# Pre-norm graph transformer layer: graph attention, self-attention and feed-forward

A Trainium2 kernel in raw Bass, and a series of changes to it. Each change is traced through the code, then its result is given.

The kernel runs a graph transformer layer on two samples at a time, with sample 1 half a layer out of step with sample 0. `arrange` turns a graph of steps with costs and predecessors into one list, and every engine issues its own steps in the order of that list. The tensor engine writes four PSUM banks per sample (`BA` to `BD`); the scalar engine takes the high part of a result that is multiplied again, and the vector engine or GpSimd takes the remainder as the low part. Semaphores counted by `gat`, `row` and `of` order the engines at run time. The step graph must therefore put every step behind the steps that its semaphore waits need.

## The inputs

The reference program's inputs, by name, type and shape:

~~~text
x: float32 [32, 256, 256]
adj: int32 [256, 256]
L0_gnn_W: float32 [256, 512]
L0_gnn_b: float32 [256]
L1_gnn_W: float32 [256, 256]
L1_gnn_a_src: float32 [256]
L1_gnn_a_dst: float32 [256]
L2_gnn_Wq: float32 [256, 256]
L2_gnn_bq: float32 [256]
L2_gnn_Wk: float32 [256, 256]
L2_gnn_bk: float32 [256]
L2_gnn_Wv: float32 [256, 256]
L2_gnn_bv: float32 [256]
L2_gnn_Wo: float32 [256, 256]
L2_gnn_bo: float32 [256]
L3_gnn_W_heads: float32 [4, 256, 256]
L3_gnn_a_heads: float32 [4, 512]
L3_gnn_W_out: float32 [1024, 256]
L3_gnn_a_out: float32 [512]
L3_gnn_w1: float32 [256, 256]
L3_gnn_b1: float32 [256]
L3_gnn_w2: float32 [256, 256]
L3_gnn_b2: float32 [256]
L3_gnn_ln_gamma: float32 [256]
L3_gnn_ln_beta: float32 [256]
~~~

## The kernel

This version passes the check below. Parts that the changes do not touch are left out, as marked.

~~~python
import concourse.bass as bass
from concourse import mybir
from contextlib import ExitStack
def adj_preln_kernel(nc, x, adj, adj_t, L0_W_t, L0_b, L1_W, L1_a_src, L1_a_dst,
                     Wq_t, bq, Wk_t, bk, Wv_t, bv, Wo_t, bo,
                     W_heads, a_heads, W_out, a_out, w1, b1, w2, b2, gamma, beta, out):
    F32, F32R = mybir.dt.float32, mybir.dt.float32r
    F16, BF16, I32 = mybir.dt.float16, mybir.dt.bfloat16, mybir.dt.int32
    ALU, ACT, AX = mybir.AluOpType, mybir.ActivationFunctionType, mybir.AxisListType
    B, N, D = x.shape
    P = 128
    C = N // P
    assert N == D == 2 * P and B % 2 == 0
    HQ = 8
    DH = D // HQ
    HG = W_heads.shape[0]
    SCALE = float(DH) ** -0.5
    BIG = 1.0e30
    EPS = 1e-5
    SLOPE = [0.2] + [0.01] * (HG + 1)
    GOUT = HG + 1
    WC = D + 2
    VC = 3 * DH + 1
    S2 = (0, 1)
    BANK = 512
    PARTS = ((0, 0), (0, 1), (1, 0))
    ROUNDS = 2
    LOOPS = B // (2 * ROUNDS)
    assert LOOPS * 2 * ROUNDS == B
    ctx = ExitStack()
    with ctx:
        def sb(name, shape, dt=F32):
            return ctx.enter_context(nc.sbuf_tensor(name, shape, dt))
        def sem(name):
            return ctx.enter_context(nc.semaphore(name))
# ... lines 36 to 67 left out
        def per(name, shape, dt=F32):
            return [sb(f"{name}_{s}", shape, dt) for s in S2]
# ... lines 70 to 98 left out
        ps = [ctx.enter_context(nc.psum_tensor(f"ps{s}", [P, 4 * BANK], F32)) for s in S2]
        BA, BB, BC, BD = range(4)
        def bank(s, k, n=N):
            return ps[s][:, k * BANK:k * BANK + 2 * n].rearrange("p (c n) -> p c n", c=2)
        def wh_banks(s):
            return ps[s][:, 0:2 * BANK].rearrange("p (c n) -> p c n", c=2)
        def bank16(s, k):
            return ps[s][:, k * BANK:(k + 1) * BANK].bitcast(F16).rearrange("p (t c n) -> p t c n", t=2, c=C)
        def f(t):
            return t.bitcast(F32)
        def wh_parts(s, g):
            return whs[s][(g - 1) % HG if g else 0]
# ... lines 111 to 113 left out
        def layer1_or_head(g):
            return w1g[:] if g == 0 else wh[:, :, C * (g - 1):C * g, :]
        def as_heads(t):
            return t[:].rearrange("p c (h d) -> p c h d", h=HQ)
        def v_part(s, k):
            return v3[s][:, :, :, k * DH:(k + 1) * DH]
        def l2_logits(s, h):
            return (tb, e1)[h % 2][s]
        def l2_probs(s, h):
            return (pr, e2)[h % 2][s]
# ... lines 124 to 126 left out
        NST = len(lent)
# ... lines 128 to 138 left out
        NU = len(units)
# ... lines 140 to 147 left out
        def column(v):
            return v.rearrange("(c p) -> p c", p=P)
# ... lines 150 to 162 left out
        with nc.Block() as block:
            @block.sync
            def _(sp):
                def load(n):
                    if NST - 5 <= n < NST:
                        sp.wait_ge(adjacency_made, 1)
                    if n >= NST:
                        is_plain = units[n - NST][2] is None
                        sp.wait_ge(split_lo[is_plain],
                                   sum((g is None) == is_plain for _, _, g in units[:n - NST + 1]))
                    sp.dma_start(stage[n], units[n][0]).then_inc(staged[n // 2], 16)
                sp.sem_inc(stored[0], 16)
                sp.dma_start(adj_i.bitcast(I32), adj.rearrange("(c p) n -> p c n", p=P)).then_inc(adj_in, 16)
                sp.dma_start(adjt_i.bitcast(I32), adj_t.rearrange("(c p) n -> p c n", p=P)).then_inc(adj_in, 16)
                for n in range(4):
                    load(n)
                for k, (a, b) in enumerate(avecs):
                    sp.dma_start(avec[k][:, 0, :], bcast(a)).then_inc(vectors_in, 16)
                    sp.dma_start(avec[k][:, 1, :], bcast(b)).then_inc(vectors_in, 16)
                sp.dma_start(degb[:, 0, :], bcast(L0_b)).then_inc(vectors_in, 16)
                sp.dma_start(bo_nan[:, 0, :], bcast(bo)).then_inc(vectors_in, 16)
                for n in range(4, NST - 5):
                    load(n)
                for dst, v in ((bv_b, bv), (b2_b, b2), (gamma_b, gamma), (beta_b, beta)):
                    sp.dma_start(dst[:], bcast(v)).then_inc(small, 16)
                for dst, v in ((bq_c, bq), (bk_c, bk), (b1_c, b1)):
                    with nc.allow_non_contiguous_dma(reason="bias columns, once"):
                        sp.dma_start(dst[:], column(v)).then_inc(small, 16)
                for s in S2:
                    sp.dma_start(xin[s][:], x[s].rearrange("(c p) d -> p c d", p=P)).then_inc(first_x, 16)
                sp.dma_start(xs[1][:], x[1].rearrange("(c p) d -> p c d", p=P)).then_inc(first_x, 16)
                for n in range(NST - 5, NU):
                    load(n)
                sp.wait_ge(small, 16 * 7)
                sp.wait_ge(first_x, 16 * 3)
            @block.gpsimd
            def _(pool):
                pool.memset(ident[:], 0.0).then_inc(pooled, 1)
                pool.memset(pow_half[:], -0.5).then_inc(pooled, 1)
                for s in S2:
                    pool.memset(v3[s][:], 1.0).then_inc(pooled, 1)
                pool.wait_ge(pooled, 4)
                pool.affine_select(out=ident[:], in_=ident[:], compare_op=ALU.not_equal, fill=1.0, base=0,
                                   pattern=[[-1, P]], channel_multiplier=1).then_inc(pooled, 1)
                pool.wait_ge(pooled, 5)
                pool.tensor_copy(ident16[:], ident[:]).then_inc(pooled, 1)
                for n, (_, dst, g) in enumerate(units):
                    if g is None:
                        pool.wait_ge(split_hi, n + 1)
                        pool.tensor_tensor(dst[:, 1], stage[n], f(dst[:, 0]), ALU.subtract)\
                            .then_inc(split_lo[True], 1)
            @block.scalar
            def _(act):
                for n, (_, dst, _) in enumerate(units):
                    act.wait_ge(staged[n // 2], all_staged(n))
                    act.activation(dst[:, 0, :, 0:D], stage[n], ACT.Copy).then_inc(split_hi, 1)
            @block.vector
            def _(dve):
# ... lines 221 to 238 left out
                dve.sem_inc(adjacency_made, 1)
                dve.wait_ge(vectors_in, 16 * (2 * len(avecs) + 2))
                for c in reversed(range(C)):
                    dve.tensor_scalar(degb[:, c, :], degb[:, 0, :], deg[:, c:c + 1], None, ALU.mult)
# ... lines 243 to 260 left out
        TE, SC, VE, PO = range(4)
        HOP = ((0.0, 0.2, 0.2, 0.2), (0.22, 0.15, 0.15, 0.17), (0.25, 0.13, 0.13, 0.16), (0.16, 0.07, 0.06, 0.1))
        def product(a, name, k, cost, early, late):
            a(name + "_hi_part", k, TE, cost * 2 / 3, *early)
            a(name, k, TE, cost / 3, (name + "_hi_part", k), late)
        def norm_chain(a, n, t, src):
            a("stats", n, VE, 0.66, src)
            a("aggr", n, VE, 0.17, ("stats", n))
            a("var", n, VE, 0.08, ("aggr", n))
            a("inv_std", n, PO, 0.63, ("var", n))
            a("rows", n, VE, 0.47, ("inv_std", n))
            transposed(a, t, ("rows", n))
        def transposed(a, t, src):
            a("rows_T", t, TE, 0.43, src)
            a("rows_hi", t, SC, 0.48, ("rows_T", t))
            a("rows_lo", t, VE, 0.6, ("rows_hi", t))
        def graph_attention(a, g, src):
            if g == GOUT:
                a("cols", g, VE, 0.07, ("join", HG))
                a("spread", g, TE, 0.45, ("cols", g), ("tmin", g - 1), ("probs_lo", g - 1))
            else:
                hi = ("rows_hi", src[1])
                product(a, "spread", g, 0.65, (hi, ("tmin", g - 1), ("probs_lo", g - 2)), src)
                product(a, "wh", g, 1.3, (hi, ("wh_lo", g - 1)), src)
                a("cols", g, VE, 0.07, ("wh", g))
            a("wh_hi", g, SC, 0.48, ("cols", g), ("attend", g - HG))
            a("wh_lo", g, VE, 0.6, ("wh_hi", g))
            a("tmin", g, VE, 0.69, ("spread", g), *(("exps", 2 * g - 2 + c) for c in range(C)))
            a("top", g, VE, 0.08, ("tmin", g), ("cols", g))
            a("leaky_top", g, VE, 0.08, ("top", g))
            a("biases", g, VE, 0.16, ("leaky_top", g))
            for c in range(C):
                a("exps", C * g + c, SC, 0.8, ("biases", g), ("larger", C * g + c - C))
                a("larger", C * g + c, VE, 0.34, ("exps", C * g + c), ("probs_T", g - 1))
            a("inv_sum", g, VE, 0.08, *(("larger", C * g + c) for c in range(C)))
            if g:
                a("scale", g, SC, 0.8, ("inv_sum", g))
            a("probs_T", g, TE, 0.43, ("scale", g) if g else ("larger", C - 1),
              ("elu", g - 1) if g == GOUT else ("tmin", g + 1) if 1 <= g < HG else ("rows_lo", 4))
            a("probs_hi", g, SC, 0.48, ("probs_T", g), ("attend", g - 1))
            a("probs_lo", g, VE, 0.6, ("probs_hi", g))
            product(a, "attend", g, 1.3, (("probs_hi", g), ("wh_lo", g), ("elu", g - 1)), ("probs_lo", g))
            if g:
                a("elu_relu", g, SC, 0.48, ("attend", g), ("elu", g - 1))
                a("elu_exp", g, SC, 0.52, ("elu_relu", g))
                a("elu", g, VE, 0.6, ("elu_exp", g), ("hid_lo", g - 1))
            if 1 <= g <= HG:
                a("hid_hi", g, SC, 0.52, ("elu", g), ("join", g - 2))
                a("hid_lo", g, *((VE, 0.6) if g == HG else (PO, 1.23)), ("hid_hi", g))
                product(a, "join", g, 1.3, (("hid_hi", g), ("wh_lo", HG)), ("hid_lo", g))
        def front(a):
            a("x_deg", 0, PO, 1.23)
            norm_chain(a, 0, 0, None)
            product(a, "mj", 0, 1.3, (("rows_hi", 0),), ("rows_lo", 0))
            a("mi", 0, TE, 1.3, ("rows_lo", 0))
            a("mj_hi", 0, SC, 0.48, ("mj", 0))
            a("mj_lo", 0, VE, 0.6, ("mj_hi", 0))
            a("x_mi", 0, VE, 0.79, ("mi", 0), ("x_deg", 0))
            product(a, "amj", 0, 1.3, (("mj_hi", 0),), ("mj_lo", 0))
            a("x1", 0, VE, 0.6, ("amj", 0), ("x_mi", 0))
            norm_chain(a, 1, 1, ("x1", 0))
            graph_attention(a, 0, ("rows_lo", 1))
            a("x2", 0, VE, 0.79, ("attend", 0), ("inv_sum", 0))
            norm_chain(a, 2, 2, ("x2", 0))
            product(a, "q", 0, 1.3, (("rows_hi", 2),), ("rows_lo", 2))
            product(a, "k", 0, 1.3, (("q_hi_part", 0),), ("q", 0))
            a("v", 0, TE, 1.3, ("k", 0))
            a("q_full", 0, VE, 0.78, ("q", 0))
            a("q_hi", 0, SC, 0.52, ("q_full", 0))
            a("q_lo", 0, PO, 1.23, ("q_hi", 0))
            a("k_full", 0, SC, 0.72, ("k", 0))
            a("k_hi", 0, SC, 0.52, ("k_full", 0))
            a("k_lo", 0, VE, 0.6, ("k_hi", 0))
            a("v_full", 0, VE, 0.67, ("v", 0))
            a("v_a", 0, SC, 0.52, ("v_full", 0))
            a("v_r", 0, PO, 1.11, ("v_a", 0))
            a("v_b", 0, SC, 0.52, ("v_r", 0))
            a("v_c", 0, PO, 1.11, ("v_b", 0))
            for h in range(HQ):
                a("scores", h, TE, 0.66, ("q_lo", 0), ("k_lo", 0), ("smin", h - 2))
                a("smin", h, VE, 0.69, ("scores", h), ("s_exp", h - 2), ("v_r", 0) if h == 1 else None)
                a("s_exp", h, SC, 0.8, ("smin", h), ("p_lo", h - 2), ("v_c", 0) if h == 1 else None)
                a("p_hi", h, SC, 0.52, ("s_exp", h), ("p_T", h - 2))
                a("p_lo", h, PO, 1.11, ("p_hi", h))
                a("p_T", h, TE, 0.45, ("p_lo", h), ("p_copy", h - 1) if h else ("v_full", 0))
                a("p_copy", h, VE, 0.6, ("p_T", h), ("values", h - 1))
                a("values", h, TE, 0.34, ("p_copy", h), ("v_c", 0), ("gather", h // 2 - 1) if h % 2 == 0 else ("values", h - 1))
                if h % 2:
                    a("gather", h // 2, VE, 0.53, ("values", h), ("normal", h // 2 - 1))
                    a("normal", h // 2, VE, 0.25, ("gather", h // 2))
            a("x_bo", 0, PO, 1.23, ("rows", 2), ("v_c", 0))
            transposed(a, TR_CTX, ("normal", HQ // 2 - 1))
            product(a, "wo", 0, 1.3, (("rows_hi", TR_CTX),), ("rows_lo", TR_CTX))
            a("x3", 0, VE, 0.6, ("wo", 0), ("x_bo", 0))
# ... lines 355 to 374 left out
        def arrange(chains):
            def hop(p, st):
                return 0.0 if p["step"][0] == st["step"][0] else HOP[p["engine"]][st["engine"]]
            todo = []
            for s, halves_of in chains:
                known, before = {}, None
                for n, half in enumerate(halves_of):
                    names, u = {}, n // 2
                    def a(name, k, engine, cost, *after):
                        todo.append(dict(step=(name, s, k, u), engine=engine, cost=cost, rest=0.0, at=None,
                                         after=after + ((name, k - 1),), before=before if len(names) < 2 else None))
                        names[(name, k)] = todo[-1]
                    half(a)
                    known.update(names)
                    for st in names.values():
                        st["after"] = [known[p] for p in st["after"] if p in known] \
                            + ([st["before"]] if st["before"] else [])
                    if half is back:
                        known, before = {}, names[("final", 0)]
            for st in reversed(todo):
                st["rest"] += st["cost"]
                for p in st["after"]:
                    p["rest"] = max(p["rest"], st["rest"] + hop(p, st))
            free, order = [0.0] * 4, []
            while todo:
                best = None
# ... lines 401 to 411 left out
            return order
        GRAIN = 0.4
        def of(u, k, n):
            return u * n + k + 1
        def nth(s, k, front_n, n, u):
            return of(u, k if s == 0 else (k - front_n) % n, n)
        TR_CTX, TR_OUT = 3, 5
        def rows_bank(t):
            return BD if t in (1, 4, TR_OUT) else BC
        def probs_bank(g):
            return BC if 1 <= g <= HG else BD
        LN_TR = (0, 1, 2, 4)
        def row(s, t, u):
            return nth(s, t, 4, 6, u)
        def norm(s, n, u):
            return nth(s, n, 3, 5, u)
        def gat(s, g, u):
            return nth(s, g, 1, HG + 2, u)
        def gat_chunk(s, g, c, u):
            return C * (gat(s, g, u) - 1) + c + 1
# ... lines 432 to 458 left out
        def run_steps(block, order, i):
            @block.sync
            def _(sp):
                if i is None:
                    sp.wait_ge(x_final[1], 1)
                    sp.dma_start(out_rows(B - 1), xs[1][:]).then_inc(stored[1], 16)
                    return
                for u in range(ROUNDS):
                    first = sp.snap((i * ROUNDS + u) * 2)
                    for s in S2:
                        nxt = sp.snap(((i * ROUNDS + u) * 2 + 2 + s) % B)
                        sp.wait_ge(rows_ready[s], row(s, 0, u))
                        sp.wait_ge(deg_ready[s], u + 1)
                        sp.dma_start(xin[s][:], x[nxt].rearrange("(c p) d -> p c d", p=P)).then_inc(loaded[s], 16)
                        o = 1 - s
                        sp.wait_ge(x_final[o], u + 1)
                        if o == 0:
                            sp.dma_start(out_rows(first), xs[0][:]).then_inc(stored[0], 16)
                        else:
                            before = sp.snap(((i * ROUNDS + u) * 2 + B - 1) % B)
                            sp.dma_start(out_rows(before), xs[1][:]).then_inc(stored[1], 16)
                for s in S2:
                    sp.wait_ge(loaded[s], 16 * ROUNDS)
            @block.gpsimd
            def _(pool):
# ... lines 484 to 496 left out
                def value_rest(s, _, u):
                    pool.wait_ge(v_a[s], u + 1)
                    pool.tensor_tensor(e2[s][:], e1[s][:], v_part(s, 0), ALU.subtract).then_inc(v_r[s], 1)
                def value_third(s, _, u):
                    pool.wait_ge(v_b[s], u + 1)
# ... lines 502 to 506 left out
                def low_of_probs(s, h, u):
                    pool.wait_ge(p_hi[s], of(u, h, HQ))
                    pool.tensor_tensor(p16[s][h % 2][:, 1], l2_probs(s, h)[:], p16[s][h % 2][:, 0],
                                       ALU.subtract).then_inc(p_lo[s], 1)
                def x_beta(s, _, u):
                    pool.wait_ge(rows_ready[s], row(s, 4, u))
# ... lines 513 to 515 left out
                def low_of_hidden(s, g, u):
                    if g == HG:
                        return
                    pool.wait_ge(hid_hi[s], of(u, g - 1, HG))
                    pool.tensor_tensor(hid_part(s, 1, g), fu[s][:], f(hid_part(s, 0, g)),
                                       ALU.subtract).then_inc(hid_lo[s], 1)
                def out_b2(s, _, u):
                    pool.wait_ge(rows_T[s], row(s, TR_OUT, u))
                    for c in range(C):
                        last = pool.tensor_tensor(fu[s][:, c, :], fu[s][:, c, :], b2_b[:], ALU.add)
                    last.then_inc(ob_ready[s], 1)
                program = dict(inv_std=inverse_std, x_deg=x_deg, q_lo=low_of_q, v_r=value_rest, v_c=value_third, x_bo=x_bo, p_lo=low_of_probs, x_beta=x_beta, hid_lo=low_of_hidden, out_b2=out_b2)
                for name, s, k, u in order:
                    if name in program:
                        program[name](s, k, u)
            @block.scalar
            def _(act):
                def high_of_rows(s, t, u):
                    act.wait_ge(rows_T[s], row(s, t, u))
                    act.activation(hT[s][:, 0], bank(s, rows_bank(t)),
                                   ACT.Relu if t in LN_TR else ACT.Copy).then_inc(rows_hi[s], 1)
                def high_of_mj(s, _, u):
                    act.wait_ge(mj_done[s], u + 1)
                    act.activation(whs[s][1][:, 0], bank(s, BA), ACT.Copy).then_inc(mj_hi[s], 1)
                def high_of_weights(s, g, u):
                    act.wait_ge(cols_read[s], gat(s, g, u))
                    act.activation(wh_parts(s, g)[:, 0], wh_banks(s)[:, :, 0:D], ACT.Copy).then_inc(wh_hi[s], 1)
                def exps(s, k, u):
                    g, c = k // C, k % C
                    act.wait_ge(bias_ready[s], gat(s, g, u))
                    if g >= 2:
                        act.wait_ge(larger_done[s], gat_chunk(s, g - 1, c, u))
                    act.activation(e1[s][:, c, :], tb[s][:, c, :], ACT.Exp,
                                   bias=bias1[g % 2][s][:, c:c + 1], scale=-1.0)
                    act.activation(e2[s][:, c, :], tb[s][:, c, :], ACT.Exp,
                                   bias=bias2[g % 2][s][:, c:c + 1], scale=-SLOPE[g]).then_inc(exp_done[s], 1)
                def scale(s, g, u):
                    act.wait_ge(sum_ready[s], nth(s, g - 1, 0, HG + 1, u))
                    for c in range(C):
                        last = act.activation(pr[s][:, c, :], pr[s][:, c, :], ACT.Copy,
                                              scale=rs[g % 2][s][:, c:c + 1])
                    last.then_inc(prob_ready[s], 1)
                def high_of_attention(s, g, u):
                    act.wait_ge(pT_done[s], gat(s, g, u))
                    if g >= 2:
                        act.wait_ge(pv_done[s], gat(s, g - 1, u))
                    act.activation(pT[s][:, 0], bank(s, probs_bank(g)), ACT.Copy).then_inc(pT_hi[s], 1)
                def relu_of_negated(s, g, u):
                    act.wait_ge(pv_done[s], gat(s, g, u))
                    if g >= 2:
                        act.wait_ge(elu_done[s], of(u, g - 2, HG))
                    act.activation(rb[s][:], bank(s, BD if g < GOUT else BC), ACT.Relu, scale=-1.0)\
                        .then_inc(elu_relu[s], 1)
                def elu_exponential(s, g, u):
                    act.wait_ge(elu_relu[s], of(u, g - 1, GOUT))
                    act.activation(rb[s][:], rb[s][:], ACT.Exp, scale=-1.0).then_inc(elu_exp[s], 1)
                def high_of_q(s, _, u):
                    act.wait_ge(q_full[s], u + 1)
                    act.activation(hid[s][:, 0, 0:C, :], fu[s][:], ACT.Copy).then_inc(q_hi[s], 1)
                def whole_k(s, _, u):
                    act.wait_ge(qkv_done[s], of(u, 1, 3))
# ... lines 577 to 579 left out
                def high_of_k(s, _, u):
                    act.wait_ge(k_full[s], C * (u + 1))
                    act.activation(hid[s][:, 0, C:2 * C, :], rb[s][:], ACT.Copy).then_inc(k_hi[s], 1)
                def value_first(s, _, u):
                    act.wait_ge(v_full[s], u + 1)
                    act.activation(v_part(s, 0), as_heads(e1[s]), ACT.Copy).then_inc(v_a[s], 1)
                def value_second(s, _, u):
                    act.wait_ge(v_r[s], u + 1)
                    act.activation(v_part(s, 1), as_heads(e2[s]), ACT.Copy).then_inc(v_b[s], 1)
                def softmax_exp(s, h, u):
                    act.wait_ge(min_ready[s], of(u, h, HQ))
# ... lines 591 to 598 left out
                def high_of_probs(s, h, u):
                    act.wait_ge(p_done[s], of(u, h, HQ))
                    if h >= 2:
                        act.wait_ge(p16_done[s], of(u, h - 2, HQ))
                    act.activation(p16[s][h % 2][:, 0], l2_probs(s, h)[:], ACT.Copy).then_inc(p_hi[s], 1)
                def high_of_hidden(s, g, u):
                    act.wait_ge(elu_done[s], of(u, g - 1, HG))
                    if g > 2:
                        act.wait_ge(joined[s], of(u, g - 3, HG))
                    act.activation(hid_part(s, 0, g), fu[s][:], ACT.Copy).then_inc(hid_hi[s], 1)
                def whole_ffn(s, _, u):
                    act.wait_ge(f1_done[s], u + 1)
# ... lines 611 to 613 left out
                def high_of_ffn(s, _, u):
                    act.wait_ge(f1_full[s], C * (u + 1))
                    act.activation(hid[s][:, 0, 0:C, :], rb[s][:], ACT.Copy).then_inc(f1_hi[s], 1)
                program = dict(rows_hi=high_of_rows, mj_hi=high_of_mj, wh_hi=high_of_weights, exps=exps, scale=scale,
                               probs_hi=high_of_attention, elu_relu=relu_of_negated, elu_exp=elu_exponential,
# ... lines 619 to 625 left out
            def _(pe):
                LEFT_FRESH = {False: ((0, 0), (0, 1)), True: ((1, 0),), None: PARTS}
                RIGHT_FRESH = {False: ((0, 0), (1, 0)), True: ((0, 1),), None: PARTS}
                def product(dst, lhs, rhs, terms, passes, low, opens=True, closes=True):
                    n = 0
                    for t in range(terms):
                        for a, b in passes[low]:
                            n += 1
                            last = pe.matmul(dst, lhs(a, t), rhs(b, t), start=(not low and opens and n == 1),
                                             stop=(low is not False and closes
                                                   and n == terms * len(passes[low])))
                    return last
                def blk(k):
                    return slice(k * P, (k + 1) * P)
                def one_bank(c, low):
                    return (low is None or c == 0), (low is None or c == C - 1)
# ... lines 642 to 661 left out
                def layer0_neighbours(s, _, u, low):
# ... lines 663 to 665 left out
                    else:
                        pe.wait_ge(rows_lo[s], row(s, 0, u))
                        rows_from(s, BA, w0[:, :, C:2 * C, :], low).then_inc(mj_done[s], 1)
                def layer0_own(s, _, u):
                    pe.wait_ge(rows_lo[s], row(s, 0, u))
                    rows_from(s, BB, w0[:, :, 0:C, :], None).then_inc(mi_done[s], 1)
                def layer0_sum(s, _, u, low):
                    if not low:
# ... lines 674 to 682 left out
                def attention_weights(s, g, u, low):
                    if not low:
                        pe.wait_ge(rows_hi[s], row(s, 4 if g else 1, u))
                        if g >= 2:
                            pe.wait_ge(wh_lo[s], gat(s, g - 1, u))
                    else:
                        pe.wait_ge(rows_lo[s], row(s, 4 if g else 1, u))
                    w = layer1_or_head(g)
                    for c in range(C):
# ... lines 692 to 695 left out
                def join_head(s, g, u, low):
                    if not low:
                        pe.wait_ge(hid_hi[s], of(u, g - 1, HG))
                        if g == 1:
                            pe.wait_ge(wh_lo[s], gat(s, HG, u))
                    else:
                        pe.wait_ge(hid_lo[s], of(u, g - 1, HG))
                    for c in range(C):
                        n = 0
# ... lines 705 to 707 left out
                                last = pe.matmul(wh_banks(s)[:, c, 0:WC], hid_part(s, a, g)[:, t, blk(c)],
                                                 wout[:, b, C * (g - 1) + t, :],
                                                 start=(g == 1 and not low and n == 1),
                                                 stop=(g == HG and low and n == C))
                    if low:
                        last.then_inc(joined[s], 1)
                def spread_targets(s, g, u, low):
                    if g >= 2 and not low:
                        pe.wait_ge(tmin_done[s], gat(s, g - 1, u))
                    if g >= 3 and not low:
                        pe.wait_ge(pT_lo[s], gat(s, g - 2, u))
                    if not low:
                        pe.wait_ge(rows_hi[s], row(s, 4 if g else 1, u))
                    else:
                        pe.wait_ge(rows_lo[s], row(s, 4 if g else 1, u))
                    w = layer1_or_head(g)
                    last = product(bank(s, BC)[:, 0, :], lambda a, t: w[:, a, t, D + 1:WC].broadcast_to([P, P]),
                                   lambda b, t: hT[s][:, b, t, :], C, RIGHT_FRESH, low)
                    if low:
                        last.then_inc(dbc_done[s], 1)
                def spread_output_targets(s, g, u):
                    pe.wait_ge(pT_lo[s], gat(s, g - 1, u))
                    pe.wait_ge(cols_read[s], gat(s, g, u))
                    for c in range(C):
                        last = pe.matmul(bank(s, BC)[:, 0, blk(c)], cols[g][s][:, c, 1:2].broadcast_to([P, P]),
                                         ident[:], start=True, stop=True)
                    last.then_inc(dbc_done[s], 1)
                def transpose_attention(s, g, u):
                    if g:
                        pe.wait_ge(prob_ready[s], nth(s, g - 1, 0, HG + 1, u))
                    else:
                        pe.wait_ge(larger_done[s], gat_chunk(s, 0, C - 1, u))
                    if g == GOUT:
                        pe.wait_ge(elu_done[s], of(u, g - 2, HG))
                    elif 1 <= g < HG:
                        pe.wait_ge(tmin_done[s], gat(s, g + 1, u))
                    for jc in range(C):
                        for c in range(C):
                            last = pe.transpose(bank(s, probs_bank(g))[:, jc, blk(c)], pr[s][:, c, blk(jc)], ident[:])
                    last.then_inc(pT_done[s], 1)
                def attend(s, g, u, low):
                    if not low:
                        pe.wait_ge(pT_hi[s], gat(s, g, u))
                        pe.wait_ge(wh_lo[s], gat(s, g, u))
                        if 2 <= g <= HG:
                            pe.wait_ge(elu_done[s], of(u, g - 2, HG))
                    else:
                        pe.wait_ge(pT_lo[s], gat(s, g, u))
                    w = wh_parts(s, g)
                    for c in range(C):
                        if 1 <= g <= HG:
                            last = product(bank(s, BD)[:, c, :], lambda a, t: w[:, a, t, blk(c)],
                                           lambda b, t: pT[s][:, b, t, :], C, RIGHT_FRESH, low,
                                           *one_bank(c, low))
                            continue
                        last = product(bank(s, BC)[:, c, :], lambda a, t: pT[s][:, a, t, blk(c)],
                                       lambda b, t: w[:, b, t, :], C, LEFT_FRESH, low,
                                       *one_bank(c, low))
                    if low:
                        last.then_inc(pv_done[s], 1)
                def query(s, _, u, low):
                    if not low:
                        pe.wait_ge(rows_hi[s], row(s, 2, u))
                        columns_from(s, BA, wq, low)
                    else:
                        pe.wait_ge(rows_lo[s], row(s, 2, u))
                        columns_from(s, BA, wq, low).then_inc(qkv_done[s], 1)
                def key(s, _, u, low):
                    last = columns_from(s, BB, wk, low)
                    if low:
                        last.then_inc(qkv_done[s], 1)
                def value(s, _, u):
                    rows_from(s, BC, wv, None).then_inc(qkv_done[s], 1)
                def scores(s, h, u):
                    if h == 0:
# ... lines 783 to 792 left out
                def transpose_probs(s, h, u):
# ... lines 794 to 803 left out
                    last.then_inc(p16_done[s], 1)
                def values(s, h, u):
                    pe.wait_ge(pT16_ready[s], of(u, h, HQ))
                    if h == 0:
                        pe.wait_ge(v_c[s], u + 1)
                    if h % 2 == 0 and h:
                        pe.wait_ge(o_used[s], of(u, h // 2 - 1, HQ // 2))
                    for c in range(C):
                        at0 = BD * BANK + ((h % 2) * C + c) * VC
                        for n, (part, kc) in enumerate(((0, 0), (0, 1), (1, 0), (1, 1))):
                            last = pe.matmul(ps[s][:, at0:at0 + VC], pT16[s][:, part, kc, blk(c)],
                                             v3[s][:, kc, h, :], start=(n == 0), stop=(n == 2 * C - 1))
                    last.then_inc(o_done[s], 1)
                def context_out(s, _, u, low):
                    if not low:
                        pe.wait_ge(rows_hi[s], row(s, TR_CTX, u))
                        rows_from(s, BA, wo, low)
                    else:
                        pe.wait_ge(rows_lo[s], row(s, TR_CTX, u))
                        rows_from(s, BA, wo, low).then_inc(wo_done[s], 1)
                def ffn_in(s, _, u, low):
                    if not low:
                        pe.wait_ge(rows_hi[s], row(s, TR_OUT, u))
                        columns_from(s, BA, wf1, low)
                    else:
                        pe.wait_ge(rows_lo[s], row(s, TR_OUT, u))
                        columns_from(s, BA, wf1, low).then_inc(f1_done[s], 1)
                def ffn_out(s, _, u, low):
# ... lines 832 to 834 left out
                        pe.wait_ge(f1_lo[s], u + 1)
                    for c in range(C):
                        last = product(bank(s, BB)[:, c, :], lambda a, t: hid[s][:, a, t, blk(c)],
                                       lambda b, t: wf2[:, b, t, :], C, LEFT_FRESH, low,
                                       *one_bank(c, low))
                    if low:
                        last.then_inc(f2_done[s], 1)
                program = dict(rows_T=transpose_rows, mi=layer0_own, probs_T=transpose_attention, v=value,
                               scores=scores, p_T=transpose_probs, values=values)
                in_two = dict(mj=layer0_neighbours, amj=layer0_sum, wh=attention_weights, join=join_head,
                              spread=spread_targets, attend=attend, q=query, k=key, wo=context_out,
                              ffn1=ffn_in, ffn2=ffn_out)
                for name, s, k, u in order:
                    if name in program:
                        program[name](s, k, u)
                    elif (name, k) == ("spread", GOUT):
                        spread_output_targets(s, k, u)
                    elif name in in_two:
                        in_two[name](s, k, u, True)
                    elif name.removesuffix("_hi_part") in in_two:
                        in_two[name.removesuffix("_hi_part")](s, k, u, False)
            @block.vector
            def _(dve):
                marks = {}
                count = [0]
                def mark(ins, key):
                    count[0] += 1
                    ins.then_inc(vstep, 1)
                    marks[key] = count[0]
                def after(key):
                    if key in marks:
                        dve.wait_ge(vstep, marks[key])
                def norm_src(s, n):
                    return xin[s] if n == 0 else e1[s] if n == 4 else xs[s]
# ... lines 869 to 880 left out
                def variance(s, n, u):
                    after(("aggr", s))
                    dve.tensor_scalar(ve[s][:], mv[s][:, :, 1], EPS, None, ALU.add).then_inc(var_ready[s], 1)
                def norm_rows(s, n, u):
                    dve.wait_ge(rstd_ready[s], norm(s, n, u))
# ... lines 886 to 889 left out
                def low_of_rows(s, t, u):
# ... lines 891 to 896 left out
                    else:
                        ins = dve.tensor_tensor(dst, src, hi, ALU.subtract)
                    ins.then_inc(rows_lo[s], 1)
                def low_of_mj(s, _, u):
                    dve.wait_ge(mj_hi[s], u + 1)
# ... lines 902 to 926 left out
                def low_of_weights(s, g, u):
                    dve.wait_ge(wh_hi[s], gat(s, g, u))
                    dve.tensor_tensor(wh_parts(s, g)[:, 1], wh_banks(s)[:, :, 0:D],
                                      f(wh_parts(s, g)[:, 0]), ALU.subtract).then_inc(wh_lo[s], 1)
                def masked_minimum(s, g, u):
                    m = maskp if g == 0 else mask3p
                    dve.wait_ge(dbc_done[s], gat(s, g, u))
                    if g >= 2:
                        dve.wait_ge(exp_done[s], gat_chunk(s, g - 1, C - 1, u))
                    for c in range(C):
                        last = dve.tensor_tensor_reduce(
                            out=tb[s][:, c, :], in0=bank(s, BC)[:, 0, :], in1=m[:, c, :], scale=1.0,
                            scalar=3.0e38, op0=ALU.add, op1=ALU.min, accum_out=dmin[s][:, c:c + 1])
                    last.then_inc(tmin_done[s], 1)
                def top_logit(s, g, u):
                    dve.wait_ge(tmin_done[s], gat(s, g, u))
                    dve.wait_ge(cols_read[s], gat(s, g, u))
                    mark(dve.tensor_tensor(zz[s][:], cols[g][s][:, :, 0], dmin[s][:], ALU.subtract), ("zz", s))
                def leaky_top(s, g, u):
# ... lines 946 to 948 left out
                def exp_biases(s, g, u):
# ... lines 950 to 952 left out
                    dve.scalar_tensor_tensor(out=bias2[g % 2][s][:], in0=src, scalar=SLOPE[g], in1=mm[s][:],
                                             op0=ALU.mult, op1=ALU.subtract).then_inc(bias_ready[s], 1)
                def larger_branch(s, k, u):
                    g, c = k // C, k % C
                    dve.wait_ge(exp_done[s], gat_chunk(s, g, c, u))
                    if g >= 2:
                        dve.wait_ge(pT_done[s], gat(s, g - 1, u))
                    dve.scalar_tensor_tensor(out=pr[s][:, c, :], in0=e1[s][:, c, :], scalar=1.0,
                                             in1=e2[s][:, c, :], op0=ALU.mult, op1=ALU.max,
# ... lines 962 to 970 left out
                def x_plus_attention(s, _, u):
                    dve.wait_ge(pv_done[s], gat(s, 0, u))
                    after(("x", s))
                    after(("rs", s))
                    for c in range(C):
                        last = dve.scalar_tensor_tensor(out=xs[s][:, c, :], in0=bank(s, BC)[:, c, :],
                                                        scalar=rs[0][s][:, c:c + 1], in1=xs[s][:, c, :],
                                                        op0=ALU.mult, op1=ALU.add)
                    mark(last, ("x", s))
                def low_of_attention(s, g, u):
                    dve.wait_ge(pT_hi[s], gat(s, g, u))
                    dve.tensor_tensor(pT[s][:, 1], bank(s, probs_bank(g)), f(pT[s][:, 0]), ALU.subtract)\
                        .then_inc(pT_lo[s], 1)
                def elu(s, g, u):
                    dve.wait_ge(elu_exp[s], of(u, g - 1, GOUT))
                    if g >= 2:
                        dve.wait_ge(hid_lo[s], of(u, g - 2, HG))
                    dve.scalar_tensor_tensor(out=fu[s][:], in0=rb[s][:], scalar=-1.0,
                                             in1=bank(s, BD if g < GOUT else BC), op0=ALU.add, op1=ALU.max)\
                        .then_inc(elu_done[s] if g < GOUT else rows_ready[s], 1)
                def low_of_last_head(s, g, u):
                    if g < HG:
                        return
                    dve.wait_ge(hid_hi[s], of(u, g - 1, HG))
                    dve.tensor_tensor(hid_part(s, 1, g), fu[s][:], f(hid_part(s, 0, g)), ALU.subtract)\
                        .then_inc(hid_lo[s], 1)
                def low_of_k(s, _, u):
                    dve.wait_ge(k_hi[s], u + 1)
                    dve.tensor_tensor(hid[s][:, 1, C:2 * C, :], rb[s][:], f(hid[s][:, 0, C:2 * C, :]),
                                      ALU.subtract).then_inc(k_lo[s], 1)
                def whole_q(s, _, u):
                    dve.wait_ge(qkv_done[s], of(u, 0, 3))
# ... lines 1003 to 1023 left out
                def copy_probs(s, h, u):
                    dve.wait_ge(p16_done[s], of(u, h, HQ))
                    if h:
                        dve.wait_ge(o_done[s], of(u, h - 1, HQ))
                    dve.tensor_copy(pT16[s][:], bank16(s, BC)).then_inc(pT16_ready[s], 1)
                def two_heads(s, p):
                    return fu[s][:, :, 2 * p * DH:(2 * p + 2) * DH].rearrange("p c (h d) -> p h c d", h=2)
# ... lines 1031 to 1096 left out
            def _(sp):
                sp.wait_ge(stored[0], 16 * (B // 2) + 16)
                sp.wait_ge(stored[1], 16 * (B // 2) + 16)
def kernel(**inputs):
# ... lines 1101 to 1104 left out
    def t(a):
        return np.ascontiguousarray(np.asarray(a).T)
# ... lines 1107 to 1118 left out
    args = [nc.dram_tensor(k, a.shape, _mybir.dt.from_np(a.dtype), kind="ExternalInput").ap()
            for k, a in arrays.items()]
    out = nc.dram_tensor("out", g["x"].shape, _mybir.dt.float32, kind="ExternalOutput").ap()
# ... lines 1122 to 1125 left out
~~~

## The check

Each version is built for the chip and then run in the instruction-level simulator with its race detector on. The run must end, and the outputs must be finite and agree with the reference within bounds. A version can fail by a data race (a PSUM bank conflict among them), a semaphore race, a deadlock, NaN or inf, wrong values, a read of memory that it has not written, or a refusal by the build. The simulator fills memory that was never written with NaN and refuses most reads of bytes that still belong to an earlier tile.

## Change 1, to the kernel above

~~~diff
--- before.py
+++ after.py
@@ -277,10 +277,10 @@
         def graph_attention(a, g, src):
             if g == GOUT:
                 a("cols", g, VE, 0.07, ("join", HG))
-                a("spread", g, TE, 0.45, ("cols", g), ("tmin", g - 1), ("probs_lo", g - 1))
+                a("spread", g, TE, 0.45, ("cols", g), ("tmin", g - 1))
             else:
                 hi = ("rows_hi", src[1])
-                product(a, "spread", g, 0.65, (hi, ("tmin", g - 1), ("probs_lo", g - 2)), src)
+                product(a, "spread", g, 0.65, (hi, ("tmin", g - 1)), src)
                 product(a, "wh", g, 1.3, (hi, ("wh_lo", g - 1)), src)
                 a("cols", g, VE, 0.07, ("wh", g))
             a("wh_hi", g, SC, 0.48, ("cols", g), ("attend", g - HG))
~~~

The change removes the `probs_lo` predecessors from both `spread` entries in the scheduler's step graph and leaves every semaphore wait in the engine programs as printed. Two things are to be checked: whether the tensor queue always reaches `transpose_attention` of head g-2 before `spread_targets` of head g waits on `pT_lo`, and whether `spread_output_targets` still follows head HG's `probs_lo` through `join` and `cols`.

`spread_targets` still holds `pe.wait_ge(pT_lo[s], gat(s, g - 2, u))` for `g >= 3`. For sample 1 in round 0, `gat(1, 1, 0)` is 1, so head 3 waits until `low_of_attention` of head 1 has raised `pT_lo[1]` to 1. In the step graph `spread_hi_part` of 3 now directly follows only `rows_hi`, `tmin` of 2 and `spread_hi_part` of 2. All three also stand before `probs_T` of 1, which lists `("tmin", g + 1)` and needs `scale` of 1 as well. The spread is never ready later than the transposes, and it enters the tensor queue ahead of them.

That closes a circle. The tensor queue stops at head 3. `low_of_attention` of head 1 waits for `pT_hi[1]`, `high_of_attention` waits for `pT_done[1]` at 1, and only the transposes behind the stopped spread raise it.

`spread` of `GOUT` still follows `cols`, `join` of `HG`, `elu`, `attend` and so `probs_lo` of `HG`. That place keeps its order, but head 3 stops the queue long before it.

Verdict: it deadlocks.

Result: the version deadlocked.

~~~text
DeadlockException: Deadlock detected!
simulate(): machine quiescent with 20 timeline(s) still parked — deadlock:
  core 0 I-1537: parked on SemWait { wait: SyncWait { sync_type: semaphore, id: 178, ant_name: Some("pT_lo1"), wait_mode: sem_ge_imm, wait_value: Some(1), wait_reg: None }, receive_overhead_ns: 12 }
  core 0 I-4206: parked on SemWait { wait: SyncWait { sync_type: semaphore, id: 174, ant_name: Some("pT_done1"), wait_mode: sem_ge_imm, wait_value: Some(1), wait_reg: None }, receive_overhead_ns: 7 }
  core 0 I-4208: parked on DeviceAcquire { device: Engine { engine: DVE, component: WAIT_STAGE }, role: OTHER, parts: DeviceParts { mask: 65535, mode: 0 } }
  core 0 I-4210: parked on DeviceAcquire { device: Engine { engine: DVE, component: WAIT_STAGE }, role: OTHER, parts: DeviceParts { mask: 65535, mode: 0 } }
[cut]
~~~

## Change 2, to the kernel above

~~~diff
--- before.py
+++ after.py
@@ -726,7 +726,7 @@
                     if low:
                         last.then_inc(dbc_done[s], 1)
                 def spread_output_targets(s, g, u):
-                    pe.wait_ge(pT_lo[s], gat(s, g - 1, u))
+                    pe.wait_ge(tmin_done[s], gat(s, g - 1, u))
                     pe.wait_ge(cols_read[s], gat(s, g, u))
                     for c in range(C):
                         last = pe.matmul(bank(s, BC)[:, 0, blk(c)], cols[g][s][:, c, 1:2].broadcast_to([P, P]),
~~~

The change makes `spread_output_targets` wait on `tmin_done` of the last head where it waited on `pT_lo` of that head. Two things are to be checked: whether the `cols_read` wait and the tensor queue's own order place the matmuls into bank `BC` after `low_of_attention` has read head HG's transposes there, and whether `masked_minimum` of head HG has finished with `BC` by then.

`probs_bank` puts head `HG`'s transposes in `BC`. `high_of_attention` reads them, then `low_of_attention`, which waits for `pT_hi` and increments `pT_lo`. In the step graph `spread` of `GOUT` follows `cols` of `GOUT`, that follows `join` of `HG`, and that follows `hid_hi`, `elu` and `attend` of `HG`. The low half of that `attend` already executed `pe.wait_ge(pT_lo[s], gat(s, g, u))` with `g` equal to `HG`, the same count as the removed wait. The Trainium skill's page "TensorE: Matmul & The Clock Gate" says that matmuls start in program order, so the later writes into `BC` lie behind that wait and behind both readers.

`masked_minimum` of `HG` reads `bank(s, BC)[:, 0, :]` twice, and its second reduction increments `tmin_done`. The new wait asks for `gat(s, HG, u)`, exactly that increment. Its step `("tmin", g - 1)` is still listed as a predecessor of `spread`, so the reduction is placed ahead of the wait. All three readers of `BC` are finished when the matmuls begin.

Verdict: it passes the check.

Result: the version passed the check.

## Change 3, on top of change 2

~~~diff
--- before.py
+++ after.py
@@ -277,10 +277,10 @@
         def graph_attention(a, g, src):
             if g == GOUT:
                 a("cols", g, VE, 0.07, ("join", HG))
-                a("spread", g, TE, 0.45, ("cols", g), ("tmin", g - 1), ("probs_lo", g - 1))
+                a("spread", g, TE, 0.45, ("cols", g), ("tmin", g - 1))
             else:
                 hi = ("rows_hi", src[1])
-                product(a, "spread", g, 0.65, (hi, ("tmin", g - 1), ("probs_lo", g - 2)), src)
+                product(a, "spread", g, 0.65, (hi, ("tmin", g - 1)), src)
                 product(a, "wh", g, 1.3, (hi, ("wh_lo", g - 1)), src)
                 a("cols", g, VE, 0.07, ("wh", g))
             a("wh_hi", g, SC, 0.48, ("cols", g), ("attend", g - HG))
@@ -295,11 +295,13 @@
             a("inv_sum", g, VE, 0.08, *(("larger", C * g + c) for c in range(C)))
             if g:
                 a("scale", g, SC, 0.8, ("inv_sum", g))
-            a("probs_T", g, TE, 0.43, ("scale", g) if g else ("larger", C - 1),
-              ("elu", g - 1) if g == GOUT else ("tmin", g + 1) if 1 <= g < HG else ("rows_lo", 4))
+            a("probs_T", g, TE, 0.43, ("scale", g) if g else ("larger", C - 1), ("elu", g - 1))
             a("probs_hi", g, SC, 0.48, ("probs_T", g), ("attend", g - 1))
             a("probs_lo", g, VE, 0.6, ("probs_hi", g))
-            product(a, "attend", g, 1.3, (("probs_hi", g), ("wh_lo", g), ("elu", g - 1)), ("probs_lo", g))
+            if 1 <= g <= HG:
+                a("attend", g, TE, 1.3, ("probs_lo", g), ("wh_lo", g))
+            else:
+                product(a, "attend", g, 1.3, (("probs_hi", g), ("wh_lo", g)), ("probs_lo", g))
             if g:
                 a("elu_relu", g, SC, 0.48, ("attend", g), ("elu", g - 1))
                 a("elu_exp", g, SC, 0.52, ("elu_relu", g))
@@ -418,8 +420,6 @@
         TR_CTX, TR_OUT = 3, 5
         def rows_bank(t):
             return BD if t in (1, 4, TR_OUT) else BC
-        def probs_bank(g):
-            return BC if 1 <= g <= HG else BD
         LN_TR = (0, 1, 2, 4)
         def row(s, t, u):
             return nth(s, t, 4, 6, u)
@@ -559,7 +559,7 @@
                     act.wait_ge(pT_done[s], gat(s, g, u))
                     if g >= 2:
                         act.wait_ge(pv_done[s], gat(s, g - 1, u))
-                    act.activation(pT[s][:, 0], bank(s, probs_bank(g)), ACT.Copy).then_inc(pT_hi[s], 1)
+                    act.activation(pT[s][:, 0], bank(s, BD), ACT.Copy).then_inc(pT_hi[s], 1)
                 def relu_of_negated(s, g, u):
                     act.wait_ge(pv_done[s], gat(s, g, u))
                     if g >= 2:
@@ -737,29 +737,28 @@
                         pe.wait_ge(prob_ready[s], nth(s, g - 1, 0, HG + 1, u))
                     else:
                         pe.wait_ge(larger_done[s], gat_chunk(s, 0, C - 1, u))
-                    if g == GOUT:
+                    if g >= 2:
                         pe.wait_ge(elu_done[s], of(u, g - 2, HG))
-                    elif 1 <= g < HG:
-                        pe.wait_ge(tmin_done[s], gat(s, g + 1, u))
                     for jc in range(C):
                         for c in range(C):
-                            last = pe.transpose(bank(s, probs_bank(g))[:, jc, blk(c)], pr[s][:, c, blk(jc)], ident[:])
+                            last = pe.transpose(bank(s, BD)[:, jc, blk(c)], pr[s][:, c, blk(jc)], ident[:])
                     last.then_inc(pT_done[s], 1)
-                def attend(s, g, u, low):
+                def attend_in_head(s, g, u):
+                    pe.wait_ge(pT_lo[s], gat(s, g, u))
+                    pe.wait_ge(wh_lo[s], gat(s, g, u))
+                    w = wh_parts(s, g)
+                    for c in range(C):
+                        last = product(bank(s, BD)[:, c, :], lambda a, t: w[:, a, t, blk(c)],
+                                       lambda b, t: pT[s][:, b, t, :], C, RIGHT_FRESH, None)
+                    last.then_inc(pv_done[s], 1)
+                def attend_in_rows(s, g, u, low):
                     if not low:
                         pe.wait_ge(pT_hi[s], gat(s, g, u))
                         pe.wait_ge(wh_lo[s], gat(s, g, u))
-                        if 2 <= g <= HG:
-                            pe.wait_ge(elu_done[s], of(u, g - 2, HG))
                     else:
                         pe.wait_ge(pT_lo[s], gat(s, g, u))
                     w = wh_parts(s, g)
                     for c in range(C):
-                        if 1 <= g <= HG:
-                            last = product(bank(s, BD)[:, c, :], lambda a, t: w[:, a, t, blk(c)],
-                                           lambda b, t: pT[s][:, b, t, :], C, RIGHT_FRESH, low,
-                                           *one_bank(c, low))
-                            continue
                         last = product(bank(s, BC)[:, c, :], lambda a, t: pT[s][:, a, t, blk(c)],
                                        lambda b, t: w[:, b, t, :], C, LEFT_FRESH, low,
                                        *one_bank(c, low))
@@ -841,14 +840,16 @@
                         last.then_inc(f2_done[s], 1)
                 program = dict(rows_T=transpose_rows, mi=layer0_own, probs_T=transpose_attention, v=value,
                                scores=scores, p_T=transpose_probs, values=values)
+                of_some = {("spread", GOUT): spread_output_targets}
+                of_some.update({("attend", g): attend_in_head for g in range(1, HG + 1)})
                 in_two = dict(mj=layer0_neighbours, amj=layer0_sum, wh=attention_weights, join=join_head,
-                              spread=spread_targets, attend=attend, q=query, k=key, wo=context_out,
+                              spread=spread_targets, attend=attend_in_rows, q=query, k=key, wo=context_out,
                               ffn1=ffn_in, ffn2=ffn_out)
                 for name, s, k, u in order:
                     if name in program:
                         program[name](s, k, u)
-                    elif (name, k) == ("spread", GOUT):
-                        spread_output_targets(s, k, u)
+                    elif (name, k) in of_some:
+                        of_some[name, k](s, k, u)
                     elif name in in_two:
                         in_two[name](s, k, u, True)
                     elif name.removesuffix("_hi_part") in in_two:
@@ -979,7 +980,7 @@
                     mark(last, ("x", s))
                 def low_of_attention(s, g, u):
                     dve.wait_ge(pT_hi[s], gat(s, g, u))
-                    dve.tensor_tensor(pT[s][:, 1], bank(s, probs_bank(g)), f(pT[s][:, 0]), ALU.subtract)\
+                    dve.tensor_tensor(pT[s][:, 1], bank(s, BD), f(pT[s][:, 0]), ALU.subtract)\
                         .then_inc(pT_lo[s], 1)
                 def elu(s, g, u):
                     dve.wait_ge(elu_exp[s], of(u, g - 1, GOUT))
~~~

The change moves all attention transposes to bank `BD`, computes each head's `attend` in one pass, and drops `probs_lo` from the `spread` entries of the step graph. Two things are to be checked: whether `transpose_attention` of head g-2 precedes in the tensor queue the `pT_lo` wait in `spread_targets`, and whether every reader of `BD` finishes before the next transpose or `attend_in_head` writes it.

`spread_targets` of head 4, which exists when `HG` is at least 4, keeps `pe.wait_ge(pT_lo[s], gat(s, g - 2, u))`; for sample 1 in round 0 that is a wait for 2, raised by `low_of_attention` of head 2. The graph now gives this spread only the row steps, `tmin` of 3 and the spread of 3, while `probs_T` of 2 lists `("elu", g - 1)`. Counted from the end of head 1's `exps`, `tmin` of 3 ends after 0.69 + 0.32 + 1.6 + 0.69 = 3.30 of work. `elu` of 1 needs 1.22 to the end of `scale`, then 0.43, 0.48, 0.6, 1.3, 0.48, 0.52 and 0.6, in all 5.63. The spread enters the tensor queue ahead of the transposes.

The queue then stops at head 4. `low_of_attention` of head 2 waits for `pT_hi[1]` at 2, `high_of_attention` for `pT_done[1]` at 2, and the transposes that raise it stand behind the spread.

In `BD`, `elu_done` of head g-1 follows both readers of its result, and `pT_lo` follows both readers of the transposes. That place holds, but the queue never moves on.

Verdict: it deadlocks.

Result: the version deadlocked.

~~~text
DeadlockException: Deadlock detected!
simulate(): machine quiescent with 18 timeline(s) still parked — deadlock:
  core 0 I-1608: parked on SemWait { wait: SyncWait { sync_type: semaphore, id: 178, ant_name: Some("pT_lo1"), wait_mode: sem_ge_imm, wait_value: Some(2), wait_reg: None }, receive_overhead_ns: 12 }
  core 0 I-4224: parked on SemWait { wait: SyncWait { sync_type: semaphore, id: 176, ant_name: Some("pT_hi1"), wait_mode: sem_ge_imm, wait_value: Some(2), wait_reg: None }, receive_overhead_ns: 7 }
  core 0 I-4226: parked on DeviceAcquire { device: Engine { engine: DVE, component: WAIT_STAGE }, role: OTHER, parts: DeviceParts { mask: 65535, mode: 0 } }
[cut]
~~~

## Change 4, on top of change 2

~~~diff
--- before.py
+++ after.py
@@ -295,11 +295,13 @@
             a("inv_sum", g, VE, 0.08, *(("larger", C * g + c) for c in range(C)))
             if g:
                 a("scale", g, SC, 0.8, ("inv_sum", g))
-            a("probs_T", g, TE, 0.43, ("scale", g) if g else ("larger", C - 1),
-              ("elu", g - 1) if g == GOUT else ("tmin", g + 1) if 1 <= g < HG else ("rows_lo", 4))
+            a("probs_T", g, TE, 0.43, ("scale", g) if g else ("larger", C - 1), ("elu", g - 1))
             a("probs_hi", g, SC, 0.48, ("probs_T", g), ("attend", g - 1))
             a("probs_lo", g, VE, 0.6, ("probs_hi", g))
-            product(a, "attend", g, 1.3, (("probs_hi", g), ("wh_lo", g), ("elu", g - 1)), ("probs_lo", g))
+            if 1 <= g <= HG:
+                a("attend", g, TE, 1.3, ("probs_lo", g), ("wh_lo", g))
+            else:
+                product(a, "attend", g, 1.3, (("probs_hi", g), ("wh_lo", g)), ("probs_lo", g))
             if g:
                 a("elu_relu", g, SC, 0.48, ("attend", g), ("elu", g - 1))
                 a("elu_exp", g, SC, 0.52, ("elu_relu", g))
@@ -418,8 +420,6 @@
         TR_CTX, TR_OUT = 3, 5
         def rows_bank(t):
             return BD if t in (1, 4, TR_OUT) else BC
-        def probs_bank(g):
-            return BC if 1 <= g <= HG else BD
         LN_TR = (0, 1, 2, 4)
         def row(s, t, u):
             return nth(s, t, 4, 6, u)
@@ -559,7 +559,7 @@
                     act.wait_ge(pT_done[s], gat(s, g, u))
                     if g >= 2:
                         act.wait_ge(pv_done[s], gat(s, g - 1, u))
-                    act.activation(pT[s][:, 0], bank(s, probs_bank(g)), ACT.Copy).then_inc(pT_hi[s], 1)
+                    act.activation(pT[s][:, 0], bank(s, BD), ACT.Copy).then_inc(pT_hi[s], 1)
                 def relu_of_negated(s, g, u):
                     act.wait_ge(pv_done[s], gat(s, g, u))
                     if g >= 2:
@@ -714,8 +714,6 @@
                 def spread_targets(s, g, u, low):
                     if g >= 2 and not low:
                         pe.wait_ge(tmin_done[s], gat(s, g - 1, u))
-                    if g >= 3 and not low:
-                        pe.wait_ge(pT_lo[s], gat(s, g - 2, u))
                     if not low:
                         pe.wait_ge(rows_hi[s], row(s, 4 if g else 1, u))
                     else:
@@ -737,29 +735,28 @@
                         pe.wait_ge(prob_ready[s], nth(s, g - 1, 0, HG + 1, u))
                     else:
                         pe.wait_ge(larger_done[s], gat_chunk(s, 0, C - 1, u))
-                    if g == GOUT:
+                    if g >= 2:
                         pe.wait_ge(elu_done[s], of(u, g - 2, HG))
-                    elif 1 <= g < HG:
-                        pe.wait_ge(tmin_done[s], gat(s, g + 1, u))
                     for jc in range(C):
                         for c in range(C):
-                            last = pe.transpose(bank(s, probs_bank(g))[:, jc, blk(c)], pr[s][:, c, blk(jc)], ident[:])
+                            last = pe.transpose(bank(s, BD)[:, jc, blk(c)], pr[s][:, c, blk(jc)], ident[:])
                     last.then_inc(pT_done[s], 1)
-                def attend(s, g, u, low):
+                def attend_in_head(s, g, u):
+                    pe.wait_ge(pT_lo[s], gat(s, g, u))
+                    pe.wait_ge(wh_lo[s], gat(s, g, u))
+                    w = wh_parts(s, g)
+                    for c in range(C):
+                        last = product(bank(s, BD)[:, c, :], lambda a, t: w[:, a, t, blk(c)],
+                                       lambda b, t: pT[s][:, b, t, :], C, RIGHT_FRESH, None)
+                    last.then_inc(pv_done[s], 1)
+                def attend_in_rows(s, g, u, low):
                     if not low:
                         pe.wait_ge(pT_hi[s], gat(s, g, u))
                         pe.wait_ge(wh_lo[s], gat(s, g, u))
-                        if 2 <= g <= HG:
-                            pe.wait_ge(elu_done[s], of(u, g - 2, HG))
                     else:
                         pe.wait_ge(pT_lo[s], gat(s, g, u))
                     w = wh_parts(s, g)
                     for c in range(C):
-                        if 1 <= g <= HG:
-                            last = product(bank(s, BD)[:, c, :], lambda a, t: w[:, a, t, blk(c)],
-                                           lambda b, t: pT[s][:, b, t, :], C, RIGHT_FRESH, low,
-                                           *one_bank(c, low))
-                            continue
                         last = product(bank(s, BC)[:, c, :], lambda a, t: pT[s][:, a, t, blk(c)],
                                        lambda b, t: w[:, b, t, :], C, LEFT_FRESH, low,
                                        *one_bank(c, low))
@@ -841,14 +838,16 @@
                         last.then_inc(f2_done[s], 1)
                 program = dict(rows_T=transpose_rows, mi=layer0_own, probs_T=transpose_attention, v=value,
                                scores=scores, p_T=transpose_probs, values=values)
+                of_some = {("spread", GOUT): spread_output_targets}
+                of_some.update({("attend", g): attend_in_head for g in range(1, HG + 1)})
                 in_two = dict(mj=layer0_neighbours, amj=layer0_sum, wh=attention_weights, join=join_head,
-                              spread=spread_targets, attend=attend, q=query, k=key, wo=context_out,
+                              spread=spread_targets, attend=attend_in_rows, q=query, k=key, wo=context_out,
                               ffn1=ffn_in, ffn2=ffn_out)
                 for name, s, k, u in order:
                     if name in program:
                         program[name](s, k, u)
-                    elif (name, k) == ("spread", GOUT):
-                        spread_output_targets(s, k, u)
+                    elif (name, k) in of_some:
+                        of_some[name, k](s, k, u)
                     elif name in in_two:
                         in_two[name](s, k, u, True)
                     elif name.removesuffix("_hi_part") in in_two:
@@ -979,7 +978,7 @@
                     mark(last, ("x", s))
                 def low_of_attention(s, g, u):
                     dve.wait_ge(pT_hi[s], gat(s, g, u))
-                    dve.tensor_tensor(pT[s][:, 1], bank(s, probs_bank(g)), f(pT[s][:, 0]), ALU.subtract)\
+                    dve.tensor_tensor(pT[s][:, 1], bank(s, BD), f(pT[s][:, 0]), ALU.subtract)\
                         .then_inc(pT_lo[s], 1)
                 def elu(s, g, u):
                     dve.wait_ge(elu_exp[s], of(u, g - 1, GOUT))
~~~

The change moves all attention transposes to bank `BD`, computes each head's `attend` in one pass, and removes the `pT_lo` wait from `spread_targets`. Two things are to be checked: whether `tmin_done` alone covers every earlier reader of bank `BC` before `spread_targets` writes it, and whether the `elu_done` and `pT_lo` waits order transposes, `attend_in_head` and their readers in `BD`.

`high_of_attention` and `low_of_attention` now both read `bank(s, BD)`, so no head's transposes lie in `BC`. From head 1 on, a spread fills `bank(s, BC)[:, 0, :]`, and its only reader is `masked_minimum`, whose second reduction increments `tmin_done`. `spread_targets` waits for `gat(s, g - 1, u)` of it from `g >= 2`, and `spread_output_targets` waits for head `HG`. Head 1 keeps the waits it had. `tmin_done` covers each earlier reader.

In `BD`, the transposes of head g >= 2 wait for `elu_done` at `of(u, g - 2, HG)`, the increment of head g-1. That `elu` waited for `elu_exp`, which waited for `elu_relu`, so both readers of the previous result are done. Head 1's transposes stand behind `spread` of 1, whose low half waits for `rows_lo` of 4, so the row transposes that lay in `BD` have been read. `attend_in_head` waits for `pT_lo`, which follows `pT_hi`, so both readers of the transposes are done. Each half gets six matmuls; the `start` of the second half clears bits but no data, as the Trainium skill's PSUM page states, and the first half is complete. `probs_T` lists `scale` and `elu`, and `attend` lists `probs_lo` and `wh_lo`, so each of these waits has its edge.

Verdict: it passes the check.

Result: the version passed the check.

## Change 5, on top of change 4

~~~diff
--- before.py
+++ after.py
@@ -276,11 +276,13 @@
             a("rows_lo", t, VE, 0.6, ("rows_hi", t))
         def graph_attention(a, g, src):
             if g == GOUT:
+                for h in range(1, HG + 1):
+                    product(a, "join", h, 1.3, (("hid_hi", h), ("wh_lo", HG)), ("hid_lo", h))
                 a("cols", g, VE, 0.07, ("join", HG))
-                a("spread", g, TE, 0.45, ("cols", g), ("tmin", g - 1), ("probs_lo", g - 1))
+                a("spread", g, TE, 0.45, ("cols", g), ("tmin", g - 1))
             else:
                 hi = ("rows_hi", src[1])
-                product(a, "spread", g, 0.65, (hi, ("tmin", g - 1), ("probs_lo", g - 2)), src)
+                product(a, "spread", g, 0.65, (hi, ("tmin", g - 1)), src)
                 product(a, "wh", g, 1.3, (hi, ("wh_lo", g - 1)), src)
                 a("cols", g, VE, 0.07, ("wh", g))
             a("wh_hi", g, SC, 0.48, ("cols", g), ("attend", g - HG))
@@ -309,7 +311,6 @@
             if 1 <= g <= HG:
                 a("hid_hi", g, SC, 0.52, ("elu", g), ("join", g - 2))
                 a("hid_lo", g, *((VE, 0.6) if g == HG else (PO, 1.23)), ("hid_hi", g))
-                product(a, "join", g, 1.3, (("hid_hi", g), ("wh_lo", HG)), ("hid_lo", g))
         def front(a):
             a("x_deg", 0, PO, 1.23)
             norm_chain(a, 0, 0, None)
~~~

The change emits the `join` steps in the output layer's block and drops `probs_lo` from the `spread` entries, while predecessors are still resolved after each half is built. Two things are to be checked: whether `hid_hi` keeps its edge to the later-emitted `join` of head g-2, and whether bank `BC` is free of readers at each `spread` under the remaining `tmin_done` and `cols_read` waits.

`half(a)` first emits every step of a half, then `known.update(names)` runs, and only then is each `after` list looked up in `known`. `hid_hi` of 3 names `("join", 1)`, emitted later in the block for `GOUT` but present by then, so the edge stays. It matches `act.wait_ge(joined[s], of(u, g - 3, HG))`, a wait for 1 in round 0. `join` of 1 needs `hid_hi` of 1, `hid_lo` of 1 and `wh_lo` of `HG`, none of which follows `hid_hi` of 3. The list holds `join` of 1, then `hid_hi` of 3, then `join_hi_part` of 3, and no circle arises.

All attention transposes lie in `BD`, so `masked_minimum` is the only reader of a spread in `BC`. `spread_targets` waits for `tmin_done` of head g-1 from `g >= 2`. `spread_output_targets` waits for `tmin_done` of `HG` and for `cols_read` of `GOUT`. The remaining edges `("tmin", g - 1)`, `("cols", g)`, `hi` and `src` name exactly the steps behind the waits on `tmin_done`, `cols_read`, `rows_hi` and `rows_lo`. `BC` is free, and each wait is served.

Verdict: it passes the check.

Result: the version passed the check.
